# Second attention layer: the last unit's square sums, norms, scores and scaling moved earlier across TensorE, ScalarE and VectorE

A Trainium2 kernel in raw Bass, reviewed for correctness before it was run.

## The reference

~~~python
import numpy as np
import jax
import jax.numpy as jnp
def _softmax(x, axis=-1):
    return jax.nn.softmax(x, axis=axis)
def _gelu(x):
    return jax.nn.gelu(x, approximate=True)
def _silu(x):
    return jax.nn.silu(x)
def _sigmoid(x):
    return jax.nn.sigmoid(x)
def _layernorm(x, axis=-1, eps=1e-05):
    m = jnp.mean(x, axis=axis, keepdims=True)
    v = jnp.var(x, axis=axis, keepdims=True)
    return (x - m) / jnp.sqrt(v + eps)
def _scatter_add(tgt, idx, src, axis=0):
    return tgt.at[idx].add(src)
def _segment_sum(src, seg, n):
    return jax.ops.segment_sum(src, seg, n)
kernel_name = 'mk_flamingo_gated_d2_seqx_r8_bb069c'
def setup_inputs(seed: int=0):
    np.random.seed(seed)
    _w = jnp.asarray
    def _rec_inputs():
        import jax
        import jax.numpy as jnp
        _rk = jax.random.key(seed)
        x = -0.0003929 + 0.9999 * jax.random.normal(jax.random.fold_in(_rk, 1), (16, 64, 512), jnp.float32)
        _lenS = 64 - jax.random.randint(jax.random.fold_in(_rk, 7), (16,), 0, max(1, 64 // 4) + 1, jnp.int32)
        _lenS2 = 64 - jax.random.randint(jax.random.fold_in(_rk, 8), (16,), 0, max(1, 64 // 4) + 1, jnp.int32)
        _ctx_4096P = jax.random.normal(jax.random.fold_in(_rk, 11), (16, 16, 512), jnp.float32)
        _ctx_4096c = jax.random.dirichlet(jax.random.fold_in(_rk, 511), 0.3 * jnp.ones((16,), jnp.float32), (16, 64))
        _ctx_4096t = jnp.einsum('bsk,bkd->bsd', _ctx_4096c, _ctx_4096P)
        _ctx_4096t = _ctx_4096t * jax.lax.rsqrt(jnp.mean(jnp.square(_ctx_4096t)) + 1e-12) * 0.953939
        ctx_4096 = 2.81802e-05 + 1.00001 * (_ctx_4096t + 0.3 * jax.random.normal(jax.random.fold_in(_rk, 611), (16, 64, 512), jnp.float32))
        pos_BxS2 = jnp.broadcast_to(jnp.arange(64, dtype=jnp.int32), (16, 64))
        _validS = jnp.arange(64)[None, :] < _lenS[:, None]
        _validS2 = jnp.arange(64)[None, :] < _lenS2[:, None]
        _causal = jnp.tril(jnp.ones((64, 64), dtype=bool))
        mask_BxSxS2_ik0 = jnp.where(jnp.broadcast_to(_validS2[:, None, :], (16, 64, 64)), 0, 1).astype(jnp.int32)
        mask_1x1xSxS2_ff0 = jnp.where(jnp.ones((1, 1, 64, 64), dtype=bool), 0.0, -1000000000.0).astype(jnp.float32)
        _g = jax.random.normal(jax.random.fold_in(_rk, 9001), (2, 2), jnp.float32)
        _g = jnp.sign(_g) * jnp.maximum(jnp.abs(_g), 1.0) + (_g == 0) * 1.0
        g_xattn = _g[0]
        g_ffn = _g[1]
        return (x, ctx_4096, pos_BxS2, mask_BxSxS2_ik0, mask_1x1xSxS2_ff0, g_xattn, g_ffn)
    x, ctx_4096, pos_BxS2, mask_BxSxS2_ik0, mask_1x1xSxS2_ff0, g_xattn, g_ffn = _rec_inputs()
    def _L0_xattn_setup():
        import jax, jax.numpy as jnp
        import numpy as np
        B, S, E = (2, 256, 512)
        H, KVH, D = (32, 8, 128)
        GROUPS = H // KVH
        MAX_POS = 512
        ROPE_THETA = 10000.0
        def _rope_tables(max_pos, dim, theta):
            inv_freq = 1.0 / theta ** (jnp.arange(0, dim, 2, dtype=jnp.float32) / dim)
            t = jnp.arange(max_pos, dtype=jnp.float32)
            freqs = jnp.einsum('i,j->ij', t, inv_freq)
            emb = jnp.concatenate([freqs, freqs], axis=-1)
            return (jnp.cos(emb), jnp.sin(emb))
        def _rotate_half(x):
            x1, x2 = (x[..., :x.shape[-1] // 2], x[..., x.shape[-1] // 2:])
            return jnp.concatenate([-x2, x1], axis=-1)
        key = jax.random.key(seed)
        ks = jax.random.split(key, 8)
        scale_w = 1.0 / np.sqrt(E)
        query = jax.random.normal(ks[0], (B, S, E), dtype=jnp.float32)
        k_in = jax.random.normal(ks[1], (B, S, E), dtype=jnp.float32)
        v_in = jax.random.normal(ks[2], (B, S, E), dtype=jnp.float32)
        position_ids = jnp.broadcast_to(jnp.arange(S, dtype=jnp.int64), (B, S))
        src_mask = jnp.tril(jnp.ones((S, S), dtype=jnp.int32))
        src_mask = jnp.broadcast_to(src_mask, (B, S, S))
        Wq = jax.random.normal(ks[3], (E, H * D), dtype=jnp.float32) * scale_w
        Wk = jax.random.normal(ks[4], (E, KVH * D), dtype=jnp.float32) * scale_w
        Wv = jax.random.normal(ks[5], (E, KVH * D), dtype=jnp.float32) * scale_w
        Wo = jax.random.normal(ks[6], (H * D, E), dtype=jnp.float32) * scale_w
        return {'query': query, 'key': k_in, 'value': v_in, 'position_ids': position_ids, 'src_mask': src_mask, 'Wq': Wq, 'Wk': Wk, 'Wv': Wv, 'Wo': Wo}
    _L0_xattn_all = _L0_xattn_setup()
    _L0_xattn_in = {k: v for k, v in _L0_xattn_all.items() if k in ('Wq', 'Wk', 'Wv', 'Wo')}
    del _L0_xattn_all
    def _L0_ffn_setup():
        import jax, jax.numpy as jnp
        import numpy as np
        NUM_EXPERTS = 16
        TOP_K = 2
        INTER = 56
        key = jax.random.key(seed)
        k1, k2, k3, k4, k5 = jax.random.split(key, 5)
        B, S, H = (4, 256, 512)
        scale = 0.02
        return {'hid': jax.random.normal(k1, (B, S, H), dtype=jnp.float32), 'gate_w': jax.random.normal(k2, (NUM_EXPERTS, H), dtype=jnp.float32) * scale, 'u': jax.random.normal(k3, (NUM_EXPERTS * INTER, H), dtype=jnp.float32) * scale, 'g': jax.random.normal(k4, (NUM_EXPERTS * INTER, H), dtype=jnp.float32) * scale, 'd': jax.random.normal(k5, (H, NUM_EXPERTS * INTER), dtype=jnp.float32) * scale}
    _L0_ffn_all = _L0_ffn_setup()
    _L0_ffn_in = {k: v for k, v in _L0_ffn_all.items() if k in ('gate_w', 'u', 'g', 'd')}
    del _L0_ffn_all
    def _L1_xattn_setup():
        import jax, jax.numpy as jnp
        import numpy as np
        B, Q, K, D = (1, 128, 6404, 512)
        H, KVH, HD = (32, 8, 128)
        GROUPS = H // KVH
        EPS = 1e-05
        def _rmsnorm(x, w):
            xf = x.astype(jnp.float32)
            var = jnp.mean(xf * xf, axis=-1, keepdims=True)
            return (xf * jax.lax.rsqrt(var + EPS)).astype(x.dtype) * w
        key = jax.random.key(seed)
        ks = jax.random.split(key, 8)
        s = 0.02
        return {'hidden_states': jax.random.normal(ks[0], (B, Q, D), jnp.float32), 'cross_attention_states': jax.random.normal(ks[1], (B, K, D), jnp.float32), 'attention_mask': jnp.zeros((B, 1, Q, K), jnp.float32), 'Wq': jax.random.normal(ks[2], (H * HD, D), jnp.float32) * s, 'Wk': jax.random.normal(ks[3], (KVH * HD, D), jnp.float32) * s, 'Wv': jax.random.normal(ks[4], (KVH * HD, D), jnp.float32) * s, 'Wo': jax.random.normal(ks[5], (D, H * HD), jnp.float32) * s, 'q_norm_w': jnp.ones((HD,), jnp.float32), 'k_norm_w': jnp.ones((HD,), jnp.float32)}
    _L1_xattn_all = _L1_xattn_setup()
    _L1_xattn_in = {k: v for k, v in _L1_xattn_all.items() if k in ('Wq', 'Wk', 'Wv', 'Wo', 'q_norm_w', 'k_norm_w')}
    del _L1_xattn_all
    def _L1_ffn_setup():
        import jax, jax.numpy as jnp
        import numpy as np
        LORA_R = 16
        SCALE = 16.0 / np.sqrt(16.0)
        NUM_EXPERTS = 4
        TOP_K = 2
        IN_F = 512
        OUT_F = 512
        key = jax.random.key(seed)
        k_x, k_a, k_b, k_r = jax.random.split(key, 4)
        x = jax.random.normal(k_x, (2, 256, IN_F), dtype=jnp.float32)
        A = jax.random.normal(k_a, (NUM_EXPERTS, LORA_R, IN_F), dtype=jnp.float32) * (1.0 / np.sqrt(IN_F))
        B = jax.random.normal(k_b, (NUM_EXPERTS, OUT_F, LORA_R), dtype=jnp.float32) * 0.02
        Wr = jax.random.normal(k_r, (NUM_EXPERTS, IN_F), dtype=jnp.float32) * 0.02
        return {'x': x, 'A': A, 'B': B, 'Wr': Wr}
    _L1_ffn_all = _L1_ffn_setup()
    _L1_ffn_in = {k: v for k, v in _L1_ffn_all.items() if k in ('A', 'B', 'Wr')}
    del _L1_ffn_all
    return {'x': x, 'ctx_4096': ctx_4096, 'pos_BxS2': pos_BxS2, 'mask_BxSxS2_ik0': mask_BxSxS2_ik0, 'mask_1x1xSxS2_ff0': mask_1x1xSxS2_ff0, 'g_xattn': g_xattn, 'g_ffn': g_ffn, 'L0_xattn_Wq': _L0_xattn_in['Wq'], 'L0_xattn_Wk': _L0_xattn_in['Wk'], 'L0_xattn_Wv': _L0_xattn_in['Wv'], 'L0_xattn_Wo': _L0_xattn_in['Wo'], 'L0_ffn_gate_w': _L0_ffn_in['gate_w'], 'L0_ffn_u': _L0_ffn_in['u'], 'L0_ffn_g': _L0_ffn_in['g'], 'L0_ffn_d': _L0_ffn_in['d'], 'L1_xattn_Wq': _L1_xattn_in['Wq'], 'L1_xattn_Wk': _L1_xattn_in['Wk'], 'L1_xattn_Wv': _L1_xattn_in['Wv'], 'L1_xattn_Wo': _L1_xattn_in['Wo'], 'L1_xattn_q_norm_w': _L1_xattn_in['q_norm_w'], 'L1_xattn_k_norm_w': _L1_xattn_in['k_norm_w'], 'L1_ffn_A': _L1_ffn_in['A'], 'L1_ffn_B': _L1_ffn_in['B'], 'L1_ffn_Wr': _L1_ffn_in['Wr']}
def reference(x, ctx_4096, pos_BxS2, mask_BxSxS2_ik0, mask_1x1xSxS2_ff0, g_xattn, g_ffn, L0_xattn_Wq, L0_xattn_Wk, L0_xattn_Wv, L0_xattn_Wo, L0_ffn_gate_w, L0_ffn_u, L0_ffn_g, L0_ffn_d, L1_xattn_Wq, L1_xattn_Wk, L1_xattn_Wv, L1_xattn_Wo, L1_xattn_q_norm_w, L1_xattn_k_norm_w, L1_ffn_A, L1_ffn_B, L1_ffn_Wr):
    import jax
    import jax.numpy as jnp
    def _L0_xattn_ref(query, key, value, position_ids, src_mask, Wq, Wk, Wv, Wo):
        import jax, jax.numpy as jnp
        import numpy as np
        B, S, E = (2, 256, 512)
        H, KVH, D = (32, 8, 128)
        GROUPS = H // KVH
        MAX_POS = 512
        ROPE_THETA = 10000.0
        def _rope_tables(max_pos, dim, theta):
            inv_freq = 1.0 / theta ** (jnp.arange(0, dim, 2, dtype=jnp.float32) / dim)
            t = jnp.arange(max_pos, dtype=jnp.float32)
            freqs = jnp.einsum('i,j->ij', t, inv_freq)
            emb = jnp.concatenate([freqs, freqs], axis=-1)
            return (jnp.cos(emb), jnp.sin(emb))
        def _rotate_half(x):
            x1, x2 = (x[..., :x.shape[-1] // 2], x[..., x.shape[-1] // 2:])
            return jnp.concatenate([-x2, x1], axis=-1)
        nb, q_len, _ = query.shape
        q = (query @ Wq).reshape(nb, q_len, H, D).transpose(0, 2, 1, 3)
        k = (key @ Wk).reshape(nb, q_len, KVH, D).transpose(0, 2, 1, 3)
        v = (value @ Wv).reshape(nb, q_len, KVH, D).transpose(0, 2, 1, 3)
        cos_t, sin_t = _rope_tables(MAX_POS, D, ROPE_THETA)
        cos = cos_t[position_ids][:, None]
        sin = sin_t[position_ids][:, None]
        q = q * cos + _rotate_half(q) * sin
        k = k * cos + _rotate_half(k) * sin
        k = jnp.repeat(k, GROUPS, axis=1)
        v = jnp.repeat(v, GROUPS, axis=1)
        scores = jnp.einsum('bhqd,bhkd->bhqk', q, k) / jnp.sqrt(jnp.float32(D))
        mask = src_mask[:, None]
        scores = jnp.where(mask == 0, jnp.float32(-1000000000.0), scores)
        attn = jax.nn.softmax(scores, axis=-1)
        x = jnp.einsum('bhqk,bhkd->bhqd', attn, v)
        x = x.transpose(0, 2, 1, 3).reshape(nb, q_len, H * D)
        return x @ Wo
    def _L0_ffn_ref(hid, gate_w, u, g, d):
        import jax, jax.numpy as jnp
        import numpy as np
        NUM_EXPERTS = 16
        TOP_K = 2
        INTER = 56
        B, S, H = hid.shape
        x = hid.reshape(-1, H)
        bs = x.shape[0]
        logits = x @ gate_w.T
        probs = jax.nn.softmax(logits.astype(jnp.float32), axis=-1)
        vals, idx = jax.lax.top_k(probs, TOP_K)
        vals = vals / jnp.sum(vals, axis=-1, keepdims=True)
        rows = jnp.arange(bs)[:, None]
        w = jnp.zeros((bs, NUM_EXPERTS), dtype=jnp.float32).at[rows, idx].set(vals)
        w = w.astype(x.dtype)
        gate_out = (x @ g.T).reshape(bs, NUM_EXPERTS, INTER)
        up_out = (x @ u.T).reshape(bs, NUM_EXPERTS, INTER)
        h = jax.nn.silu(gate_out) * up_out
        d_r = d.reshape(H, NUM_EXPERTS, INTER)
        out = jnp.einsum('bei,hei,be->bh', h, d_r, w)
        return out.reshape(B, S, H)
    def _L1_xattn_ref(hidden_states, cross_attention_states, attention_mask, Wq, Wk, Wv, Wo, q_norm_w, k_norm_w):
        import jax, jax.numpy as jnp
        import numpy as np
        B, Q, K, D = (1, 128, 6404, 512)
        H, KVH, HD = (32, 8, 128)
        GROUPS = H // KVH
        EPS = 1e-05
        def _rmsnorm(x, w):
            xf = x.astype(jnp.float32)
            var = jnp.mean(xf * xf, axis=-1, keepdims=True)
            return (xf * jax.lax.rsqrt(var + EPS)).astype(x.dtype) * w
        bsz, q_len, _ = hidden_states.shape
        kv_len = cross_attention_states.shape[1]
        q = (hidden_states @ Wq.T).reshape(bsz, q_len, H, HD).transpose(0, 2, 1, 3)
        k = (cross_attention_states @ Wk.T).reshape(bsz, kv_len, KVH, HD).transpose(0, 2, 1, 3)
        v = (cross_attention_states @ Wv.T).reshape(bsz, kv_len, KVH, HD).transpose(0, 2, 1, 3)
        q = _rmsnorm(q, q_norm_w)
        k = jnp.repeat(k, GROUPS, axis=1)
        v = jnp.repeat(v, GROUPS, axis=1)
        k = _rmsnorm(k, k_norm_w)
        scale = 1.0 / np.sqrt(HD)
        scores = jnp.einsum('bhqd,bhkd->bhqk', q, k) * scale
        scores = scores + attention_mask[:, :, :, :kv_len]
        probs = jax.nn.softmax(scores.astype(jnp.float32), axis=-1).astype(q.dtype)
        out = jnp.einsum('bhqk,bhkd->bhqd', probs, v)
        out = out.transpose(0, 2, 1, 3).reshape(bsz, q_len, H * HD)
        return out @ Wo.T
    def _L1_ffn_ref(x, A, B, Wr):
        import jax, jax.numpy as jnp
        import numpy as np
        LORA_R = 16
        SCALE = 16.0 / np.sqrt(16.0)
        NUM_EXPERTS = 4
        TOP_K = 2
        IN_F = 512
        OUT_F = 512
        orig_shape = x.shape
        flat = x.reshape(-1, orig_shape[-1])
        logits = flat @ Wr.T
        topk_vals, topk_idx = jax.lax.top_k(logits, TOP_K)
        T = flat.shape[0]
        neg_inf = jnp.finfo(logits.dtype).min
        sparse = jnp.full_like(logits, neg_inf)
        rows = jnp.arange(T)[:, None]
        sparse = sparse.at[rows, topk_idx].set(topk_vals)
        gates = jax.nn.softmax(sparse, axis=-1)
        mid = jnp.einsum('tf,erf->ter', flat, A)
        all_deltas = jnp.einsum('ter,eor->teo', mid, B) * SCALE
        delta = jnp.sum(gates[:, :, None] * all_deltas, axis=1)
        return delta.reshape(*orig_shape[:-1], -1)
    x = x + jnp.tanh(g_xattn[0]) * _L0_xattn_ref(_layernorm(x, axis=-1), ctx_4096, ctx_4096, pos_BxS2, mask_BxSxS2_ik0, L0_xattn_Wq, L0_xattn_Wk, L0_xattn_Wv, L0_xattn_Wo)
    x = x + jnp.tanh(g_ffn[0]) * _L0_ffn_ref(_layernorm(x, axis=-1), L0_ffn_gate_w, L0_ffn_u, L0_ffn_g, L0_ffn_d)
    x = x + jnp.tanh(g_xattn[1]) * _L1_xattn_ref(_layernorm(x, axis=-1), ctx_4096, mask_1x1xSxS2_ff0, L1_xattn_Wq, L1_xattn_Wk, L1_xattn_Wv, L1_xattn_Wo, L1_xattn_q_norm_w, L1_xattn_k_norm_w)
    x = x + jnp.tanh(g_ffn[1]) * _L1_ffn_ref(_layernorm(x, axis=-1), L1_ffn_A, L1_ffn_B, L1_ffn_Wr)
    return x
_drawn_inputs = setup_inputs
def setup_inputs(seed=0):
    import zlib
    import numpy as np
    out = dict(_drawn_inputs(seed))
    spreads = {'g_ffn': (-1.0, 0.6), 'L1_xattn_q_norm_w': (1.0, 0.6), 'L1_xattn_k_norm_w': (1.0, 0.6)}
    factors = {'L0_ffn_gate_w': 8.0, 'L0_ffn_u': 8.0, 'L0_ffn_g': 8.0, 'L0_ffn_d': 8.0}
    for name, (base, spread) in spreads.items():
        noise = np.random.default_rng([zlib.crc32(name.encode()), seed]).standard_normal(out[name].shape)
        drawn = base * np.exp(spread * noise) if base else spread * noise
        out[name] = jnp.asarray(drawn.astype(out[name].dtype))
    for name, factor in factors.items():
        out[name] = (out[name] * factor).astype(out[name].dtype)
    return out
~~~

## The kernel before

This version passed the check below.

Parts that the change does not touch are left out, as marked.

~~~python
from contextlib import ExitStack
import concourse.bass as bass
import numpy as np
from concourse import mybir
P = 128
B, S, E = 16, 64, 512
T = B * S
NT = T // P
KC = E // P
H, G, D = 32, 8, 128
J = H // G
GB = 4
NB = G // GB
BW = GB * D
HALF = T // 2
PAIRS = NT // 2
JS = J * S
SC = PAIRS * JS
QB = 32
NQ = SC // QB
MAX_POS, THETA = 512, 10000.0
NX, INTER = 16, 56
FI = NX * INTER
FT = FI // P
FH = FI // 2
XH = NX // 2
LX, LR, LO = 4, 16, 512
LM = LX * LR
LORA_SCALE = 16.0 / float(np.sqrt(16.0))
EPS = 1e-5
MASKED = -1000000000.0
BIG = 3.0e38
TAKEN, NO_MATCH = 3.3e38, 3.2e38
F32 = mybir.dt.float32
FR = mybir.dt.float32r
I32 = mybir.dt.int32
ALU = mybir.AluOpType
ACT = mybir.ActivationFunctionType
AX = mybir.AxisListType.X
# ... lines 40 to 45 left out
def build(nc, x, ctx_in, pos, mask0, mask1, g_xattn, g_ffn, Wq0, Wk0, Wv0, Wo0, gate_w, up_w, glu_w, down_w,
          Wq1, Wk1, Wv1, Wo1, q_norm, k_norm, lora_a, lora_b, lora_r, rope_q_table, rope_k_table, out):
    stack = ExitStack()
    class Stage:
        def __init__(self, name, again=None, earlier=None):
            self.name, self.made, self.earlier = name, again.made if again else {}, earlier or {}
        def __getitem__(self, what):
            if what not in self.made:
                self.made[what] = stack.enter_context(nc.semaphore(f"{self.name}_{what}"))
# ... lines 55 to 57 left out
    def alloc(where, *buffers):
        return [where.enter_context(nc.sbuf_tensor(n, shape, dt)) for n, shape, dt in buffers]
    with stack:
        ps_q = [stack.enter_context(nc.psum_tensor(f"ps_q{i}", [P, 512], F32)) for i in range(2)]
        ps_s = stack.enter_context(nc.psum_tensor("ps_s", [P, SC], F32))
        ps_b = [stack.enter_context(nc.psum_tensor(f"ps_b{i}", [P, 512], F32)) for i in range(4)]
# ... lines 64 to 72 left out
        kT_dram = nc.dram_tensor("kT_spill", [2, G, P, T], F32, kind="Internal").ap()
        v_hi_dram = nc.dram_tensor("v_hi_spill", [2, G, P, T], F32, kind="Internal").ap()
        v_lo_dram = nc.dram_tensor("v_lo_spill", [2, G, P, T], F32, kind="Internal").ap()
# ... lines 76 to 160 left out
        WQ, WK, WV, WO = [Wq0, Wq1], [Wk0, Wk1], [Wv0, Wv1], [Wo0, Wo1]
# ... lines 162 to 176 left out
        HALVES = ((0, PAIRS), (PAIRS, NT))
        PARTS = ((0, PAIRS), (PAIRS, NT - 1), (NT - 1, NT))
# ... lines 179 to 186 left out
        def ln_norm(dve, c, i):
# ... lines 188 to 191 left out
            nc.vector.tensor_scalar(ln_buf[:, i % 2, :], x_sb[:, i, :], ln_mv[:, i, 0:1], ln_rs_sb[:, i:i + 1],
                                    ALU.subtract, ALU.mult).then_inc(c["normed"], 1)
        def ln_turn(pe, c, i):
            pe.wait_ge(*c("normed", i + 1))
# ... lines 196 to 249 left out
        def prep_dve(dve):
# ... lines 251 to 253 left out
            dve.wait_ge(c["pos_ok"], 1)
            nc.vector.tensor_scalar(pos_t[:, :], pos_f[:, :], 0.0, float(MAX_POS), ALU.is_lt, ALU.mult).then_inc(c["pos_ok"], 1)
            dve.wait_ge(c["pos_ok"], 2)
            nc.vector.tensor_tensor(pos_f[:, :], pos_f[:, :], pos_t[:, :], ALU.add).then_inc(c["pos_ok"], 1)
# ... lines 258 to 484 left out
        def kv_dve(dve):
# ... lines 486 to 488 left out
            for cb in range(NB):
# ... lines 490 to 498 left out
                for i in range(NT):
# ... lines 500 to 507 left out
                    for u in range(2):
                        nc.vector.tensor_tensor(t1[:, :, u, :], key[:, :, u, :], cos, ALU.mult).then_inc(c["k_cos"], 1)
                    nc.vector.scalar_tensor_tensor(t2[:, :, 0, :], key[:, :, 1, :], -1.0, sin, ALU.mult, ALU.mult).then_inc(c["k_cos"], 1)
                    nc.vector.tensor_tensor(t2[:, :, 1, :], key[:, :, 0, :], sin, ALU.mult).then_inc(c["k_read0"], 1)
                for i in range(NT):
                    values_lo(0, i)
# ... lines 514 to 517 left out
                for i in range(NT):
# ... lines 519 to 524 left out
                    nc.vector.tensor_tensor(k_t1[:, i % 2, :].rearrange("p (g d) -> p g d", g=GB), ps_q[i % 2].rearrange("p (g d) -> p g d", g=GB),
                                            wide(k_ss[:, 2, :], D), ALU.mult).then_inc(c["k_done1"], 1)
                    if 2 <= i < 2 + KC:
                        weights_lo(3, i - 2)
# ... lines 529 to 541 left out
        def att_load_wq(sp, lay, g):
            if lay == 0:
                view = Wq0.rearrange("(k p) (g n) -> g p k n", p=P, g=G)[g]
            else:
                view = Wq1.rearrange("(g j p) e -> g p j e", p=P, g=G)[g]
            sp.dma_start(wq_raw[:, :, :], view).then_inc(att[lay]["wq_in"], 16)
# ... lines 548 to 560 left out
        def att_wq_high(act, lay, g, j):
            c = att[lay]
            if lay:
                act.wait_ge(*c("wq_t", 4 * g + j + 1))
                src = ps_q[j % 2].rearrange("p (k d) -> p k d", k=KC)
            else:
                act.wait_ge(*c("wq_in", 16 * (g + 1)))
                if not (isinstance(g, int) and g == 0):
                    act.wait_ge(*c("q_done", 8 * g - J + j + 1))
                src = wq_raw[:, :, j * D:(j + 1) * D]
            nc.scalar.activation(wq_hi[:, :, j * D:(j + 1) * D], src, ACT.Copy).then_inc(c["wq_hi"], 1)
        def att_wq_low(pool, lay, g, j):
            c = att[lay]
            pool.wait_ge(*c("wq_hi", 4 * g + j + 1))
            nc.gpsimd.tensor_tensor(wq_lo[:, :, j * D:(j + 1) * D], wq_raw[:, :, j * D:(j + 1) * D],
                                    wq_hi[:, :, j * D:(j + 1) * D].bitcast(F32), ALU.subtract).then_inc(c["wq_lo"], 1)
        def att_wq_low_turned(dve, g, j):
            c = att[1]
            dve.wait_ge(*c("wq_hi", 4 * g + j + 1))
            nc.vector.tensor_tensor(wq_lo[:, :, j * D:(j + 1) * D], ps_q[j % 2].rearrange("p (k d) -> p k d", k=KC),
                                    wq_hi[:, :, j * D:(j + 1) * D].bitcast(F32), ALU.subtract).then_inc(c["wq_lo"], 1)
        def att_wq_split(sp, lay, n):
            sp.wait_ge(*att[lay]("wq_hi", 4 * n))
            sp.wait_ge(*att[lay]("wq_lo", 4 * n))
        def first_scores(lay, g, h):
            return lay == 0 and isinstance(g, int) and (g, h) == (0, 1)
        def second_first_scores(lay, g, h):
            return lay == 1 and isinstance(g, int) and (g, h) == (0, 1)
        def att_mask(eng, lay, u, h):
            c = att[lay]
            if lay == 0:
                if isinstance(u, int) and u == 0:
                    eng.wait_ge(*c("masks", 2))
                eng.wait_ge(*c("s_kept", u + 1))
                sc = s_sb.rearrange("p (t j n) -> p t j n", t=PAIRS, j=J)
                m = offset0[:, h, :, :, :].rearrange("p t a k -> p t (a k)").unsqueeze(2).to_broadcast([P, PAIRS, J, S])
            else:
                eng.wait_ge(*c("s_turned", u + 1))
                sc = s_sb.rearrange("p (n k) -> p n k", k=S)
                m = mask1_sb.rearrange("p a k -> p (a k)").unsqueeze(1).to_broadcast([P, PAIRS * J, S])
            eng.tensor_tensor(sc, sc, m, ALU.add).then_inc(c["s_masked"], 1)
        def att_shift(eng, lay, u):
            c = att[lay]
            eng.wait_ge(*c("s_max", u + 1))
            sc = s_sb.rearrange("p (n k) -> p n k", k=QB)
            eng.tensor_tensor(sc, sc, wide(mx_c[:, :], QB), ALU.subtract).then_inc(c["s_shifted"], 1)
        def att_normalise(eng, lay, u):
            c = att[lay]
            eng.wait_ge(*c("p_rec", u + 1))
            pr = p_sb.rearrange("p (n k) -> p n k", k=QB)
            eng.tensor_tensor(pr, pr, wide(p_rec[:, :], QB), ALU.mult).then_inc(c["p_normed"], 1)
        def att_probs_low(eng, lay, u):
            c = att[lay]
            eng.wait_ge(*c("p_hi", u + 1))
            eng.tensor_tensor(p_lo[:, :], pT[:, :], p_hi[:, :].bitcast(F32), ALU.subtract).then_inc(c["p_lo"], 1)
        def att_sync(sp, lay):
            c = att[lay]
            def load_wo(g):
                if lay == 0:
                    view = Wo0.rearrange("(g j p) e -> g p j e", p=P, g=G)[g]
                else:
                    view = Wo1.rearrange("(k p) (g n) -> g p k n", p=P, g=G)[g]
                sp.dma_start(wo_raw[:, :, :], view).then_inc(c["wo_in"], 16)
# ... lines 624 to 631 left out
            if lay == 0:
                sp.wait_ge(kv["k_spilled"], 16 * 2 * NB)
                sp.wait_ge(kv["v_spilled"], 16 * 2 * GB * 2 * NB)
            else:
                sp.wait_ge(moe["u_done"], 2 * NT)
            load_k(0, 0)
# ... lines 638 to 650 left out
            if lay == 0:
                moe_load_g(sp)
            else:
                lora_load(sp)
            if lay:
                att_wq_split(sp, lay, 1)
                att_load_wq(sp, lay, 1)
            sp.wait_ge(*c("scored", 1))
            load_k(1, 0)
            att_wq_split(sp, lay, 2)
            att_load_wq(sp, lay, 2)
            def steady(g, wq, k):
                wo_split(g)
                load_wo(g)
                sp.wait_ge(*c("scored", 2 * g))
                load_k(g, 1)
                if k:
                    sp.wait_ge(*c("scored", 2 * g + 1))
                    load_k(g + 1, 0)
                sp.wait_ge(*c("o_done", 8 * g))
# ... lines 671 to 678 left out
        LN_BESIDE = {0: (0, 1), 1: (2, 3), 2: (), 3: ()}
# ... lines 680 to 689 left out
        def att_pe(pe, lay, beside):
            c = att[lay]
            def project(g, h, j):
# ... lines 693 to 697 left out
                if not (isinstance(g, int) and n < 2):
                    pe.wait_ge(*c("q_rot" if lay else "q_read", n - 1))
                for k in range(KC):
                    last = three(ps_q[j % 2][:, :], wq_hi[:, k, j * D:(j + 1) * D], wq_lo[:, k, j * D:(j + 1) * D],
                                 hT_hi[:, k, h * HALF:(h + 1) * HALF], hT_lo[:, k, h * HALF:(h + 1) * HALF], k == 0, k == KC - 1)
                last.then_inc(c["q_done"], 1)
            def square_sums(u, h):
                pe.wait_ge(*c("q_sq", 4 * u + 4))
                if isinstance(u, int) and u == 0:
                    pe.wait_ge(*lns[2]("lo", NT))
                else:
                    pe.wait_ge(*c("s_scaled", u))
                for t in range(PAIRS):
                    for par in range(2):
                        b = (2 * t + par) * S
                        last = nc.tensor.matmul(ps_s[par * S:(par + 1) * S, t * JS:(t + 1) * JS], ones[:, :], q_sq[:, :, b:b + S],
                                                start=True, stop=True)
                last.then_inc(c["ssq"], 1)
            def score(u, h, g):
                pe.wait_ge(*c("q_rot", 4 * u + 4))
                pe.wait_ge(*c(f"k_in{h}", 16 * (g + 1)))
                if lay:
                    pe.wait_ge(*c("r_ln", u + 1))
                elif not (isinstance(u, int) and u == 0):
                    pe.wait_ge(*c("s_turned", u))
                for t in range(PAIRS):
                    for par in range(2):
                        b = (2 * t + par) * S
                        last = nc.tensor.matmul(ps_s[par * S:(par + 1) * S, t * JS:(t + 1) * JS], kT[:, h, b:b + S], qT[:, h, :, b:b + S],
                                                start=True, stop=True)
                last.then_inc(c["scored"], 1)
            def values(u, h, g):
                pe.wait_ge(*c("p_hi", u + 1))
                pe.wait_ge(*c("p_lo", u + 1))
                pe.wait_ge(*c("v_in", 32 * (g + 1)))
                if not (isinstance(u, int) and u == 0):
                    pe.wait_ge(*c("y_added", 4 * u))
                if lay and h == 0:
# ... lines 736 to 758 left out
            def wo_turn(g):
                pe.wait_ge(*c("wo_in", 16 * (g + 1)))
                if not (isinstance(g, int) and g == 0):
                    pe.wait_ge(*c("y_added", 8 * g))
                for j in range(J):
# ... lines 764 to 766 left out
            def step(g, h, do_project, do_score, do_finish, next_wq):
                us, up = 2 * g + h - 1, 2 * g + h - 2
                if do_score and lay and not (isinstance(g, int) and (g, h) == (1, 0)):
                    square_sums(us, 1 - h)
                at_first = lay and isinstance(g, int) and (g, h) == (0, 0)
                if do_project:
                    project(g, h, 0)
                if first_scores(lay, g, h):
                    project(g, h, 1)
                if do_score:
                    score(us, 1 - h, g if h else g - 1)
                if lay and do_finish and h == 0:
                    wo_turn(g - 1)
                if do_project:
                    if not first_scores(lay, g, h):
                        project(g, h, 1)
                    if at_first:
                        ln_turn(pe, lns[2], PAIRS)
                        ln_turn(pe, lns[2], PAIRS + 1)
                    project(g, h, 2)
                    if at_first:
                        ln_turn(pe, lns[2], PAIRS + 2)
                        ln_turn(pe, lns[2], PAIRS + 3)
                if do_finish:
                    values(up, h, g - 1)
                if do_project:
                    project(g, h, 3)
                for t in range(PAIRS):
                    if lay and next_wq:
                        att_wq_turn(pe, g + 1, t)
                    if second_first_scores(lay, g, h) and t == 1:
                        square_sums(us + 1, 1)
                    if do_finish:
                        project_out(up, h, g - 1, t)
            if lay == 0:
                pe.wait_ge(*lns[0]("lo", NT))
                pe.wait_ge(kv["v_lo"], 2 * NT * NB)
            else:
                pe.wait_ge(*lns[2]("lo", PAIRS))
            att_steps(pe, step)
            last = 2 * G - 1
            if lay:
                square_sums(last, 1)
                wo_turn(G - 1)
            score(last, 1, G - 1)
            beside(0, -1)
            for h in range(2):
                values(last - 1 + h, h, G - 1)
                for t in range(PAIRS):
                    project_out(last - 1 + h, h, G - 1, t)
                    for i in LN_BESIDE[t] if h else ():
                        ln_turn(pe, lns[2 * lay + 1], i)
                    beside(h, t)
        def att_act(act, lay, beside):
            c = att[lay]
            def wo_high(g, j):
                if lay:
                    act.wait_ge(*c("wo_t", 4 * g + j + 1))
                    src = ps_b[j][:, :]
                else:
                    act.wait_ge(*c("wo_in", 16 * (g + 1)))
                    if not (isinstance(g, int) and g == 0):
                        act.wait_ge(*c("y_done", 8 * g))
                    src = wo_raw[:, j, :]
                nc.scalar.activation(wo_hi[:, j, :], src, ACT.Copy).then_inc(c["wo_hi"], 1)
            def queries(u, h, j):
                act.wait_ge(*c("q_done", 4 * u + j + 1))
                if j == 0 and not (isinstance(u, int) and u == 0):
                    act.wait_ge(*c("ssq", u))
                nc.scalar.activation(q_sq[:, j, :], ps_q[j % 2][:, :], ACT.Square).then_inc(c["q_sq"], 1)
                nc.scalar.activation(qT[:, h, j, :], ps_q[j % 2][:, :], ACT.Copy, scale=qk_w[:, 0:1]).then_inc(c["q_rot"], 1)
            def norms(u):
                act.wait_ge(*c("ssq", u + 1))
                if not (isinstance(u, int) and u == 0):
                    act.wait_ge(*c("s_scaled", u))
                nc.scalar.activation(r_q[:, :], ps_s[:, :], ACT.Ln, bias=eps_rms[:, 0:1]).then_inc(c["r_ln"], 1)
                act.wait_ge(*c("r_ln", u + 1))
                nc.scalar.activation(r_q[:, :], r_q[:, :], ACT.Exp, bias=zero_b[:, 0:1], scale=-0.5).then_inc(c["r_q"], 1)
            def exponentials(u):
                act.wait_ge(*c("s_shifted", u + 1))
                nc.scalar.activation(p_sb[:, :], s_sb[:, :], ACT.Exp, bias=zero_b[:, 0:1]).then_inc(c["p_exp"], 1)
            def probs_high(u):
                act.wait_ge(*c("p_turned", u + 1))
                if not (isinstance(u, int) and u == 0):
                    act.wait_ge(*c("o_done", 4 * u))
                nc.scalar.activation(p_hi[:, :], pT[:, :], ACT.Copy).then_inc(c["p_hi"], 1)
# ... lines 853 to 857 left out
            def step(g, h, do_project, do_score, do_finish, next_wq):
                uq, us, up = 2 * g + h, 2 * g + h - 1, 2 * g + h - 2
                if do_score and lay:
                    norms(us)
                if do_finish and h == 0 and lay == 0 and not (isinstance(g, int) and g == 1):
                    for j in range(J):
                        wo_high(g - 1, j)
                for j in range(J):
                    if first_scores(lay, g, h):
                        wo_high(0, j)
                    if j == 3 and do_finish:
                        for n in range(4):
                            out_high(up, n)
                    if second_first_scores(lay, g, h) and j == 3:
                        exponentials(us)
                    if do_project and lay:
                        queries(uq, h, j)
                        if isinstance(g, int) and (g, h) == (0, 0) and j in (1, 2):
                            ln_high(act, lns[2], PAIRS + 2 * j - 2)
                            ln_high(act, lns[2], PAIRS + 2 * j - 1)
                    if next_wq and lay == 0 and j < 3:
                        att_wq_high(act, lay, g + 1, j)
                    if j == 0 and do_finish and h == 0 and lay:
                        for jj in range(J):
                            wo_high(g - 1, jj)
                if next_wq and lay:
                    att_wq_high(act, lay, g + 1, 0)
                if do_score and not second_first_scores(lay, g, h):
                    exponentials(us)
                if next_wq:
                    for j in (1, 2) if lay else (3,):
                        att_wq_high(act, lay, g + 1, j)
                if do_score:
                    probs_high(us)
                if next_wq and lay:
                    att_wq_high(act, lay, g + 1, 3)
            if lay:
                act.wait_ge(*c("qk_w", 1))
            att_steps(act, step)
            last = 2 * G - 1
            if lay:
                norms(last)
            for j in range(J):
                wo_high(G - 1, j)
            beside(0, -1)
            for n in range(4):
                out_high(last - 1, n)
            exponentials(last)
            beside(0, 0)
            probs_high(last)
            beside(0, 1)
            beside(0, 2)
            beside(0, 3)
            for n in range(4):
                out_high(last, n)
            ln_sd(act, lns[2 * lay + 1], 0)
            for t in range(PAIRS):
                for i in LN_BESIDE[t]:
                    ln_high(act, lns[2 * lay + 1], i)
                beside(1, t)
        def att_pool(pool, lay):
            c = att[lay]
            def wo_low(g, j):
                pool.wait_ge(*c("wo_hi", 4 * g + j + 1))
                nc.gpsimd.tensor_tensor(wo_lo[:, j, :], wo_raw[:, j, :], wo_hi[:, j, :].bitcast(F32), ALU.subtract).then_inc(c["wo_lo"], 1)
            def rotate(u, h, j):
                pool.wait_ge(*c("q_read", 4 * u + j + 1))
                nc.gpsimd.tensor_tensor(qT[:, h, j, :], q_t1[:, j % 2, :], q_t2[:, j % 2, :], ALU.add).then_inc(c["q_rot"], 1)
            def step(g, h, do_project, do_score, do_finish, next_wq):
# ... lines 927 to 930 left out
                def split(wo, wq):
                    if lay == 0:
                        for j in wo if do_finish and h == 0 and not (isinstance(g, int) and g == 1) else ():
                            wo_low(g - 1, j)
                        for j in wq if next_wq else ():
                            att_wq_low(pool, lay, g + 1, j)
                if first_scores(lay, g, h):
# ... lines 938 to 944 left out
                    for j in range(J):
                        wo_low(0, j)
                    return
                if second_first_scores(lay, g, h):
                    return
                split((0, 1), ())
                added(0)
# ... lines 952 to 966 left out
            if lay:
                pool.wait_ge(*c("mask_in", 16 * 4))
            att_steps(pool, step)
            if lay == 0:
                step(G, 0, False, False, True, False)
                att_normalise(pool, lay, 2 * G - 1)
                att_probs_low(pool, lay, 2 * G - 1)
        def att_dve(dve, lay, beside):
            c = att[lay]
            def wo_low(g, j):
                dve.wait_ge(*c("wo_hi", 4 * g + j + 1))
                nc.vector.tensor_tensor(wo_lo[:, j, :], ps_b[j][:, :], wo_hi[:, j, :].bitcast(F32), ALU.subtract).then_inc(c["wo_lo"], 1)
            def rotate(u, h, j):
                n = 4 * u + j
                dve.wait_ge(*c("q_done", n + 1))
                if not (isinstance(u, int) and n < 2):
                    dve.wait_ge(*c("q_rot", n - 1))
                tok = slice(h * HALF, (h + 1) * HALF)
                half = D // 2
                nc.vector.tensor_tensor(q_t1[:, j % 2, :], ps_q[j % 2][:, :], cos_q[:, tok], ALU.mult).then_inc(c["q_cos"], 1)
                nc.vector.tensor_tensor(q_t2[0:half, j % 2, :], ps_q[j % 2][half:D, :], sin_q[half:D, tok], ALU.mult).then_inc(c["q_cos"], 1)
                nc.vector.tensor_tensor(q_t2[half:D, j % 2, :], ps_q[j % 2][0:half, :], sin_q[0:half, tok], ALU.mult).then_inc(c["q_read"], 1)
            def masks():
                dve.wait_ge(*c("mask_in", 16 * 4 * 2 * 2))
                nc.vector.tensor_scalar(keep0[:, :], mask_i[:, :], 0.0, None, ALU.not_equal).then_inc(c["masks"], 1)
                nc.vector.tensor_scalar(offset0[:, :], mask_i[:, :], 0.0, MASKED, ALU.is_equal, ALU.mult).then_inc(c["masks"], 1)
                dve.wait_ge(*c("masks", 2))
            def turn_scores(u, h):
                dve.wait_ge(*c("scored", u + 1))
                src = ps_s[:, :]
                if lay:
                    dve.wait_ge(*c("r_q", u + 1))
                    nc.vector.tensor_tensor(p_sb[:, :], ps_s[:, :], r_q[:, :], ALU.mult).then_inc(c["s_scaled"], 1)
                    dve.wait_ge(*c("s_scaled", u + 1))
                    src = p_sb[:, :]
                nc.vector.transpose(s_sb[:, :], src).then_inc(c["s_turned"], 1)
                if lay == 0:
                    dve.wait_ge(*c("s_turned", u + 1))
                    sc = s_sb.rearrange("p (t j n) -> p t j n", t=PAIRS, j=J)
                    m = keep0[:, h, :, :, :].rearrange("p t a k -> p t (a k)").unsqueeze(2).to_broadcast([P, PAIRS, J, S])
                    nc.vector.tensor_tensor(sc, sc, m, ALU.mult).then_inc(c["s_kept"], 1)
            def across(dst, src):
                for k in range(4):
                    last = nc.vector.tensor_copy(dst[k * QB:(k + 1) * QB, :], src[(k ^ 1) * QB:((k ^ 1) + 1) * QB, :])
                return last
            def maxima(u):
                dve.wait_ge(*c("s_masked", u + 1))
                nc.vector.tensor_reduce(mx_a[:, :], s_sb.rearrange("p (n k) -> p n k", k=QB), AX, ALU.max).then_inc(c["mx_part"], 1)
                dve.wait_ge(*c("mx_part", u + 1))
                across(mx_b, mx_a).then_inc(c["mx_other"], 1)
                dve.wait_ge(*c("mx_other", u + 1))
                nc.vector.tensor_tensor(mx_c[:, :], mx_a[:, :], mx_b[:, :], ALU.max).then_inc(c["s_max"], 1)
            def sums(u):
                dve.wait_ge(*c("p_exp", u + 1))
                nc.vector.tensor_reduce(sm_a[:, :], p_sb.rearrange("p (n k) -> p n k", k=QB), AX, ALU.add).then_inc(c["sm_part"], 1)
                dve.wait_ge(*c("sm_part", u + 1))
                across(sm_b, sm_a).then_inc(c["sm_other"], 1)
                dve.wait_ge(*c("sm_other", u + 1))
                nc.vector.tensor_tensor(sm_c[:, :], sm_a[:, :], sm_b[:, :], ALU.add).then_inc(c["sm_all"], 1)
                dve.wait_ge(*c("sm_all", u + 1))
                nc.vector.reciprocal(p_rec[:, :], sm_c[:, :]).then_inc(c["p_rec"], 1)
            def turn_probs(u):
                dve.wait_ge(*c("p_normed", u + 1))
                nc.vector.transpose(pT[:, :], p_sb[:, :]).then_inc(c["p_turned"], 1)
            def out_low(u, n):
                half, par = divmod(n, 2)
# ... lines 1033 to 1036 left out
            def add_output(u, h, t):
                n = 4 * u + t
                dve.wait_ge(*c("y_done", n + 1))
                if not (isinstance(u, int) and u == 0):
                    dve.wait_ge(*c("y_added", 4 * u))
                i = h * PAIRS + t
                nc.vector.scalar_tensor_tensor(x_sb[:, i, :], ps_b[t][:, :], gates[:, lay:lay + 1], x_sb[:, i, :],
                                               ALU.mult, ALU.add).then_inc(c["y_added"], 1)
            def step(g, h, do_project, do_score, do_finish, next_wq):
                uq, us, up = 2 * g + h, 2 * g + h - 1, 2 * g + h - 2
# ... lines 1047 to 1054 left out
                if first_scores(lay, g, h):
# ... lines 1056 to 1067 left out
                    att_probs_low(dve, lay, us)
                    return
                if second_first_scores(lay, g, h):
                    turn_scores(us, 1 - h)
# ... lines 1072 to 1082 left out
                    end(3)
                    return
                if not (isinstance(g, int) and (g, h) == (1, 0)):
                    rotated(0)
                if lay == 0 and isinstance(g, int) and (g, h) == (0, 0):
# ... lines 1088 to 1096 left out
                    out_low(up, 0)
                    out_low(up, 1)
                if do_score:
                    maxima(us)
                if do_finish:
                    out_low(up, 2)
                    out_low(up, 3)
                rotated(3)
                end(0)
                if do_score:
                    sums(us)
                end(1)
                end(2)
                if do_score:
                    turn_probs(us)
                end(3)
            if lay:
                dve.wait_ge(*c("qk_in", 32))
                nc.vector.tensor_tensor(qk_w[:, :], qk_in[:, 0:1], qk_in[:, 1:2], ALU.mult).then_inc(c["qk_w"], 1)
                ln_stat(dve, lns[2], NT - 1, lambda i: (moe["x_added"], i + 1))
                ln_rs(dve, lns[2], 1)
                ln_second(dve, lns[2], lambda i: None)
            att_steps(dve, step)
            last, ln = 2 * G - 1, lns[2 * lay + 1]
            added = lambda i: c("y_added", 2 * (G - 1) * PAIRS + i + 1)
            beside(0, -2)
            if lay:
                for j in range(J):
                    wo_low(G - 1, j)
            turn_scores(last, 1)
            if lay:
                att_mask(dve, lay, last, 1)
            out_low(last - 1, 0)
            out_low(last - 1, 1)
            if lay == 0:
                att_mask(dve, lay, last, 1)
            maxima(last)
            out_low(last - 1, 2)
            out_low(last - 1, 3)
            att_shift(dve, lay, last)
            if lay:
                add_output(last - 1, 0, 0)
                sums(last)
                att_normalise(dve, lay, last)
                add_output(last - 1, 0, 1)
                turn_probs(last)
                add_output(last - 1, 0, 2)
                att_probs_low(dve, lay, last)
                add_output(last - 1, 0, 3)
                beside(0, -1)
                ln_stat(dve, ln, 0, added)
                ln_stat(dve, ln, 1, added)
            else:
                beside(0, -1)
                sums(last)
# ... lines 1152 to 1192 left out
        TURNS = {(0, -1): (0, 1), (0, 0): (2, 3), (0, 1): (4,), (0, 2): (5,), (0, 3): (6, 7),
                 (1, 0): (8,), (1, 1): (9, 10), (1, 2): (11, 12), (1, 3): (13, 14)}
        def turn_bank(m):
            return ps_b[2 + m % 2] if turns[m][0] == "d" else ps_q[m % 2]
        def turned(m):
            w, n = turns[m]
            bank = turn_bank(m)
            view = bank.rearrange("p (k i) -> p k i", k=KC)
            if w == "r":
                return rT_hi[:, :, 0:NX], rT_lo[:, :, 0:NX], view[:, :, 0:NX]
            if w == "d":
                return dT_hi[:, n, :], dT_lo[:, n, :], bank[:, :]
            hi, lo = {"g": (gT_hi, gT_lo), "u": (uT_hi, uT_lo)}[w]
            return hi[:, :, n * P:(n + 1) * P], lo[:, :, n * P:(n + 1) * P], view
        def turn_pe(pe, m):
            c = moe
# ... lines 1209 to 1418 left out
        def moe_pool(pool):
# ... lines 1420 to 1426 left out
            def weigh(i, half):
# ... lines 1428 to 1431 left out
                nc.gpsimd.tensor_tensor(hid[:, half * FH:(half + 1) * FH].rearrange("p (e n) -> p e n", e=XH),
                                        gated_values(i)[:, half, :].rearrange("p (e n) -> p e n", e=XH), wide(w, INTER), ALU.mult).then_inc(c["hid"], 1)
            def tile(i, r, after):
                if after:
# ... lines 1436 to 1451 left out
        def moe_dve(dve):
            c = moe
            def gated(i, half):
                dve.wait_ge(c["silu"], 2 * i + half + 1)
                dve.wait_ge(c["u_done"], 2 * i + half + 1)
                if not (isinstance(i, int) and i < 2):
                    before = 0 if isinstance(i, int) and i == 2 else i - 1
                    dve.wait_ge(c["hid"], 2 * before + half + 1)
                nc.vector.tensor_tensor(gated_values(i)[:, half, :], ps_b[half][:, 0:FH], sg[:, half, :], ALU.mult).then_inc(c["gu"], 1)
            def hidden_lo(i):
                for b, (n0, n1) in enumerate(((0, 4), (4, FT))):
# ... lines 1463 to 1465 left out
            def add_output(i, r):
                dve.wait_ge(c["down"], i + 1)
                xi = x_sb[:, bass.ds(i, 1), :].rearrange("p o e -> p (o e)")
                nc.vector.scalar_tensor_tensor(xi, ps_b[2 + r][:, :], gates[:, 2:3], xi, ALU.mult, ALU.add).then_inc(c["x_added"], 1)
            def tile(i, r):
                gated(i, 0)
# ... lines 1472 to 1498 left out
            dve.wait_ge(c["route"], 3)
            nc.vector.tensor_tensor(x_p[:, :, :], x_ex[:, :, :], wide(x_rec[:, :], NX), ALU.mult).then_inc(c["route"], 1)
            dve.wait_ge(c["route"], 4)
            for i in range(NT):
# ... lines 1503 to 1515 left out
            dve.wait_ge(c["route"], 9 + 2 * NT)
            nc.vector.tensor_tensor(x_w[:, :, :], x_p[:, :, :], wide(x_rec[:, :], NX), ALU.mult).then_inc(c["x_w"], 1)
            gated(1, 1)
            for m in (20, 21):
# ... lines 1520 to 1563 left out
        LN = LM + LX
# ... lines 1565 to 1671 left out
        def lora_dve(dve):
            c = lora
            steps = 7 + 2 * PAIRS
            def route(h):
# ... lines 1676 to 1691 left out
                dve.wait_ge(c["route"], done + 3 + 2 * PAIRS)
                nc.vector.tensor_scalar(l_rep[:, own, :], l_rep[:, own, :], TAKEN, -BIG, ALU.is_lt, ALU.mult).then_inc(c["route"], 1)
                nc.vector.tensor_tensor(l_lg[:, own, 0:LX], l_lg[:, own, 0:LX], wide(l_mx[:, own], LX), ALU.subtract).then_inc(c["l_lg"], 1)
                dve.wait_ge(c["route"], done + 4 + 2 * PAIRS)
                dve.wait_ge(c["l_lg"], 2 * h + 1)
                nc.vector.tensor_tensor(l_lg[:, own, 0:LX], l_lg[:, own, 0:LX], l_rep[:, own, 0:LX], ALU.add).then_inc(c["l_lg"], 1)
            def gate(h):
# ... lines 1699 to 1705 left out
                dve.wait_ge(c["route"], done + 2)
                nc.vector.tensor_tensor(l_ex[:, own, :], l_ex[:, own, :], wide(l_rec[:, own], LX), ALU.mult).then_inc(c["route"], 1)
                dve.wait_ge(c["route"], done + 3)
                for e in range(LX):
                    last = nc.vector.tensor_tensor(l_m[:, own, e, :], mid[:, :, e * LR:(e + 1) * LR], wide(l_ex[:, own, e], LR), ALU.mult)
                    last.then_inc(c["gated" if e == LX - 1 else "gating"], 1)
            def mid_low(h):
                dve.wait_ge(c["mT_hi"], h + 1)
                nc.vector.tensor_tensor(mT_lo[:, h * HALF:(h + 1) * HALF], ps_q[h][0:LM, :], mT_hi[:, h * HALF:(h + 1) * HALF].bitcast(F32),
                                        ALU.subtract).then_inc(c["mT_lo"], 1)
            def add_output(i):
                dve.wait_ge(c["delta"], i + 1)
                nc.vector.scalar_tensor_tensor(x_sb[:, i, :], delta_banks[i % 4][:, :], gates[:, 3:4], x_sb[:, i, :],
                                               ALU.mult, ALU.add).then_inc(c["x_added"], 1)
            ln_norm(dve, lns[3], NT - 2)
            ln_rs(dve, lns[3], 2, PARTS)
# ... lines 1722 to 1778 left out
_INS = ["x", "ctx_4096", "pos_BxS2", "mask_BxSxS2_ik0", "mask_1x1xSxS2_ff0", "g_xattn", "g_ffn", "L0_xattn_Wq", "L0_xattn_Wk",
        "L0_xattn_Wv", "L0_xattn_Wo", "L0_ffn_gate_w", "L0_ffn_u", "L0_ffn_g", "L0_ffn_d", "L1_xattn_Wq", "L1_xattn_Wk", "L1_xattn_Wv",
        "L1_xattn_Wo", "L1_xattn_q_norm_w", "L1_xattn_k_norm_w", "L1_ffn_A", "L1_ffn_B", "L1_ffn_Wr"]
def kernel(**inputs):
# ... lines 1783 to 1786 left out
    for name in _INS:
        a = np.ascontiguousarray(inputs[name])
        arrays[f"in_{name}"] = a
        args.append(nc.dram_tensor(f"in_{name}", a.shape, mybir.dt.from_np(a.dtype), kind="ExternalInput").ap())
    for name, table in zip(("rope_q_table", "rope_k_table"), rope_constants()):
        arrays[name] = table
        args.append(nc.dram_tensor(name, table.shape, F32, kind="ExternalInput").ap())
    args.append(nc.dram_tensor("out", (B, S, E), F32, kind="ExternalOutput").ap())
# ... lines 1795 to 1798 left out
~~~

## The change

The change shortens the tail of the second attention layer. The square sums of the last unit move into the last step, after the first output projection, and ScalarE computes the matching norms right after that step's exponentials. TensorE can then issue the last scores before it turns the last output weights. VectorE scales those scores through a separate `scale_scores` before its output-weight work, so `turn_scores` only has to transpose them.

~~~diff
--- before.py
+++ after.py
@@ -585,8 +585,10 @@
         def first_scores(lay, g, h):
             return lay == 0 and isinstance(g, int) and (g, h) == (0, 1)
         def second_first_scores(lay, g, h):
             return lay == 1 and isinstance(g, int) and (g, h) == (0, 1)
+        def last_step(lay, g, h):
+            return lay == 1 and isinstance(g, int) and (g, h) == (G - 1, 1)
         def att_mask(eng, lay, u, h):
             c = att[lay]
             if lay == 0:
                 if isinstance(u, int) and u == 0:
@@ -797,19 +799,20 @@
                     if second_first_scores(lay, g, h) and t == 1:
                         square_sums(us + 1, 1)
                     if do_finish:
                         project_out(up, h, g - 1, t)
+                    if last_step(lay, g, h) and t == 0:
+                        square_sums(us + 1, 1)
             if lay == 0:
                 pe.wait_ge(*lns[0]("lo", NT))
                 pe.wait_ge(kv["v_lo"], 2 * NT * NB)
             else:
                 pe.wait_ge(*lns[2]("lo", PAIRS))
             att_steps(pe, step)
             last = 2 * G - 1
+            score(last, 1, G - 1)
             if lay:
-                square_sums(last, 1)
                 wo_turn(G - 1)
-            score(last, 1, G - 1)
             beside(0, -1)
             for h in range(2):
                 values(last - 1 + h, h, G - 1)
                 for t in range(PAIRS):
@@ -883,8 +886,10 @@
                 if next_wq and lay:
                     att_wq_high(act, lay, g + 1, 0)
                 if do_score and not second_first_scores(lay, g, h):
                     exponentials(us)
+                if last_step(lay, g, h):
+                    norms(us + 1)
                 if next_wq:
                     for j in (1, 2) if lay else (3,):
                         att_wq_high(act, lay, g + 1, j)
                 if do_score:
@@ -894,10 +899,8 @@
             if lay:
                 act.wait_ge(*c("qk_w", 1))
             att_steps(act, step)
             last = 2 * G - 1
-            if lay:
-                norms(last)
             for j in range(J):
                 wo_high(G - 1, j)
             beside(0, -1)
             for n in range(4):
@@ -990,14 +993,19 @@
                 dve.wait_ge(*c("mask_in", 16 * 4 * 2 * 2))
                 nc.vector.tensor_scalar(keep0[:, :], mask_i[:, :], 0.0, None, ALU.not_equal).then_inc(c["masks"], 1)
                 nc.vector.tensor_scalar(offset0[:, :], mask_i[:, :], 0.0, MASKED, ALU.is_equal, ALU.mult).then_inc(c["masks"], 1)
                 dve.wait_ge(*c("masks", 2))
+            def scale_scores(u):
+                dve.wait_ge(*c("scored", u + 1))
+                dve.wait_ge(*c("r_q", u + 1))
+                nc.vector.tensor_tensor(p_sb[:, :], ps_s[:, :], r_q[:, :], ALU.mult).then_inc(c["s_scaled"], 1)
             def turn_scores(u, h):
-                dve.wait_ge(*c("scored", u + 1))
                 src = ps_s[:, :]
-                if lay:
-                    dve.wait_ge(*c("r_q", u + 1))
-                    nc.vector.tensor_tensor(p_sb[:, :], ps_s[:, :], r_q[:, :], ALU.mult).then_inc(c["s_scaled"], 1)
+                if lay == 0:
+                    dve.wait_ge(*c("scored", u + 1))
+                else:
+                    if not (isinstance(u, int) and u == 2 * G - 1):
+                        scale_scores(u)
                     dve.wait_ge(*c("s_scaled", u + 1))
                     src = p_sb[:, :]
                 nc.vector.transpose(s_sb[:, :], src).then_inc(c["s_turned"], 1)
                 if lay == 0:
@@ -1120,8 +1128,9 @@
             last, ln = 2 * G - 1, lns[2 * lay + 1]
             added = lambda i: c("y_added", 2 * (G - 1) * PAIRS + i + 1)
             beside(0, -2)
             if lay:
+                scale_scores(last)
                 for j in range(J):
                     wo_low(G - 1, j)
             turn_scores(last, 1)
             if lay:
~~~

## The check

The check is the build for the chip, then a run in the instruction-level simulator with its race detector on. The run must end, and the outputs must be finite and agree with the reference within bounds. The ways it can end:

A. it passes
B. a data race: two accesses to the same memory (SBUF, PSUM or DRAM) that nothing orders, a PSUM bank conflict among them
C. a semaphore race: a wait that different increments can meet, or an increment or clear that is not ordered with a wait and can change what the wait sees
D. deadlock or hang: instructions wait on each other for ever, whether the build finds the cycle, the simulator stops, or the run times out
E. NaN or inf turns up in an output or on the way
F. wrong values: finite, but they differ from the reference by more than the check allows
G. a read of memory that was never written or still holds another tile's data, or an access out of bounds
H. the build refuses the kernel: no space, an operand or instruction that the hardware rules do not allow, or a check of the builder such as low-precision accumulation
I. the chip stops the program with an error

## The review, before the run

Numbers: G = 8, so `last` = 15. Step (7,1) has `us` = 14, `up` = 13, `us + 1` = 15.

**Emission counts.** The old tail calls `square_sums(last, 1)` and `norms(last)` are gone, and each is issued once under `last_step`. `turn_scores` skips scaling only for u = 15, where `scale_scores(last)` supplies it. `ssq`, `r_ln`, `r_q`, `scored` and `s_scaled` therefore each still reach 16. This needs the last step to be called with a Python integer g. `next_wq` must be a constant false there, so it is very likely peeled, but `att_steps` is not shown.

**Deadlock.**
- `square_sums(15)` waits for `q_sq` 64. ScalarE's `queries(15, 1, 3)` provides it before `exponentials(14)`.
- It also waits for `s_scaled` 15, from VectorE's `turn_scores(14)`.
- `norms(15)` waits for `ssq` 16. `project_out(13, ..., 0)`, which precedes it on TensorE, needs the high and low parts of output 13, and neither lies behind `norms(15)`.
- `probs_high(14)` waits for `p_turned` 15. VectorE reaches that after `end(2)`, and the remaining projections do not need `p_hi` 15.
- `score(15)` before `wo_turn(7)` needs only `q_rot` 64, `k_in1` 128 and `r_ln` 16.

No cycle found.

**`ps_s`.** Scores 14 are read by the scaling, `s_scaled` 15 gates the square sums, `ssq` 16 gates Ln, `r_ln` 16 gates scores 15, and `scored` 16 gates the scaling. This is a complete chain with no bank conflict.

**`r_q`.** Ln(15) waits for `s_scaled` 15, so the old reader is finished. VectorE waits for `r_q` 16. Safe.

**`q_sq`, `qT`, `kT`.** Their waits are kept and there are no later writers in this layer. Safe.

**`ps_b` and output weights.** `wo_turn(7)` still waits for `y_added` 56. `wo_high` waits for `wo_t`, which follows the last reading projection on in-order TensorE. Safe.

**`s_sb`, `pT`.** VectorE waited for `p_exp` 15 before writing `s_sb` again. `pT` is rewritten only after ScalarE and TensorE have passed unit 14. Safe.

**`p_sb`, the place that deserves the least trust.** `turn_probs(14)` reads it with `nc.vector.transpose(pT[:, :], p_sb[:, :])`. The next write is `nc.vector.tensor_tensor(p_sb[:, :], ps_s[:, :], r_q[:, :], ALU.mult)` for unit 15, also on VectorE. Three paths ordered them before the change:
- `r_q` 16 came from `norms(15)`, issued after `probs_high(14)`, which waits for `p_turned` 15.
- `scored` 16 came after `wo_turn(7)`, which waits for `y_added` 56. VectorE signals that after `turn_probs(14)`.
- `wo_low` waited for `wo_hi`, which also follows `probs_high(14)`.

All three are gone for this write. `norms(us + 1)` now precedes `probs_high(us)`, `score(last, ...)` precedes `wo_turn`, and `scale_scores(last)` precedes `wo_low`.

The waits left between the two accesses are `y_done` 56 and `y_added` 52 in `end(3)`, then `scored` 16 and `r_q` 16. None implies `p_turned` 15. `beside(0, -2)` is hidden and might contain a covering wait, but nothing shown says so.

Only VectorE program order remains. The Trainium skill's page "VectorE: DVE Perf Modes" says that the drain does not make a same-engine read-after-write safe without a semaphore. This case is write-after-read with at least one other VectorE instruction between, which in-order execution probably protects on the chip. The check's detector must accept program order as an ordering for it. The kernel's own style waits on same-engine semaphores throughout, for example `dve.wait_ge(*c("s_scaled", u + 1))`, and no shown line leaves such a pair unordered. A wait on `p_turned` for unit 14 would close the gap.

**Numerics, shapes, space.** The same operations run on the same operands with no new buffers. Values are unchanged if the order holds.

Chances: A 0.41, B 0.48, C 0.03, D 0.05, E 0.005, F 0.01, G 0.005, H 0.01, I 0.00.

Forecast: B

## The result

The version failed with a data race.

~~~text
RaceCondition: Single-core race (core 0)
WRITE(p_sb) without proper synchronization with prior op READ(p_sb) which is DVE instruction #1370, but this WRITE is only synchronized with DVE instructions through #1367.
Prior Instruction I-8852 : DVE StreamTranspose wait:S[att_p_normed]>=31 out=[dt.float32@pT_set:[[1024, 128], [1, 1024]]] in=[dt.float32@p_sb_set:[[1024, 128], [1, 1024]]]  update:S[att_p_turned]++1
Current Instruction I-8863 : DVE TensorTensor wait:S[att_r_q]>=16 out=[dt.float32@p_sb_set:[[1024, 128], [1, 1024]]] in=[dt.float32@ps_s_set:[[1024, 128], [1, 1024]], dt.float32@r_q_set:[[1024, 128], [1, 1024]]] op=AluOpType.mult  update:S[att_s_scaled]++1
~~~

## The repair

A later version passed the same check. Against the failing version:

~~~diff
--- before.py
+++ after.py
@@ -991,18 +991,20 @@
                 nc.vector.tensor_tensor(q_t2[half:D, j % 2, :], ps_q[j % 2][0:half, :], sin_q[0:half, tok], ALU.mult).then_inc(c["q_read"], 1)
             def masks():
                 dve.wait_ge(*c("mask_in", 16 * 4 * 2 * 2))
                 nc.vector.tensor_scalar(keep0[:, :], mask_i[:, :], 0.0, None, ALU.not_equal).then_inc(c["masks"], 1)
                 nc.vector.tensor_scalar(offset0[:, :], mask_i[:, :], 0.0, MASKED, ALU.is_equal, ALU.mult).then_inc(c["masks"], 1)
                 dve.wait_ge(*c("masks", 2))
             def scale_scores(u):
                 dve.wait_ge(*c("scored", u + 1))
                 dve.wait_ge(*c("r_q", u + 1))
+                if isinstance(u, int) and u == 2 * G - 1:
+                    dve.wait_ge(*c("p_turned", u))
                 nc.vector.tensor_tensor(p_sb[:, :], ps_s[:, :], r_q[:, :], ALU.mult).then_inc(c["s_scaled"], 1)
             def turn_scores(u, h):
                 src = ps_s[:, :]
                 if lay == 0:
                     dve.wait_ge(*c("scored", u + 1))
                 else:
                     if not (isinstance(u, int) and u == 2 * G - 1):
                         scale_scores(u)
                     dve.wait_ge(*c("s_scaled", u + 1))
~~~

## Why

**The fault.** In the second attention layer, `p_sb` holds a unit's probabilities. VectorE reads them in `turn_probs`, with `nc.vector.transpose(pT[:, :], p_sb[:, :])`. The same buffer then receives the next unit's scaled scores, through `nc.vector.tensor_tensor(p_sb[:, :], ps_s[:, :], r_q[:, :], ALU.mult)`. This is a write after a read on one engine, and after the change no semaphore orders the pair for the last unit.

**Which trip.** With G = 8, `last` is 15. The write waits for `S[att_r_q]>=16`, which is `dve.wait_ge(*c("r_q", u + 1))` with u = 15. The read waits for `S[att_p_normed]>=31`. The second layer appears to count on from the first: 16 units there plus 15 gives 31, so the read belongs to unit 14. The lines that add the offset are left out, but the numbers fit.

**How the order was lost.** Before the change, three paths led from the read to the write, none of them a wait on `p_turned` at the write itself.

- ScalarE ran `probs_high(14)`, which waits for the unit's `p_turned`, inside the last step. It ran `norms(last)` only after `att_steps`, so `r_q` 16 implied the transpose was done. The new `norms(us + 1)` stands before `probs_high(us)`.
- TensorE ran `wo_turn(G - 1)` before `score(last, 1, G - 1)`. `wo_turn` waits for the outputs of unit 13, and VectorE appears to add the last of these in `end(3)`, whose body is left out, after the transpose of unit 14. The two calls have changed places.
- VectorE ran `wo_low(G - 1, j)` before the scaling. That waits for `wo_hi`, which ScalarE issues after `probs_high(14)`. Now `scale_scores(last)` stands first.

What still precedes the write is `scored` 16 and `r_q` 16. Neither depends on the transpose any more. The detector says so: the read is DVE instruction #1370, and the write is "only synchronized with DVE instructions through #1367".

Earlier units keep their cover. `norms(us)` opens each scoring step, after the `probs_high` of the step before; step (0, 1) scores unit 0, which has no earlier unit in this layer. The simulator reported no conflict there before stopping at this one.

**The repair.** Two lines are added to `scale_scores`:

`if isinstance(u, int) and u == 2 * G - 1:`
`dve.wait_ge(*c("p_turned", u))`

With u = 15 the wait asks for the increment that the transpose of unit 14 makes on completion. VectorE cannot start the write until that increment has arrived. This is a real ordering of the two accesses and does not merely quiet the check. It cannot deadlock, because the increment comes from an instruction earlier in VectorE's own queue. The guard only confines the wait to the moved unit.

The repair changes nothing else. The early `square_sums`, the early `norms`, the scores before `wo_turn` and the scaling before `wo_low` all stay, and that version passed. The moves therefore pass this check once this wait is present.

**Not settled.** Which instruction #1367 is, and which wait covers it, cannot be counted out because the bodies of `end` and of parts of `step` are left out. Whether restoring just one of the three old paths would have been enough was not run.

## On a chip

Nothing shown settles it. The Trainium skill's page "VectorE: DVE Perf Modes" measures stale data for a same-engine read after a write with no semaphore between adjacent instructions. This fault is a write after a read, with an output addition apparently between the two, and no page or run shows such a pair going wrong.

## The review in hindsight

The forecast of B was right and named the exact pair. The deciding step was to list, for `p_sb`, every path that had ordered `turn_probs(14)` before the scaling of unit 15, and to test each against the new order: "All three are gone for this write." It then checked that `scored` 16 and `r_q` 16 do not imply `p_turned` 15, which is what the detector reported. The wait it proposed on `p_turned` for unit 14 is the repair that passed.

It left A at 0.41 because the detector might have accepted program order on VectorE, and because `beside(0, -2)` could have held a covering wait. The run answers both: the detector did not accept program order, and no hidden wait covered the pair. The counts in the review omit the offset carried from the first layer, so its `p_turned` 15 is presumably 31 in the machine. That does not affect the argument.

## What to carry to other kernels

When work is moved earlier, list for each buffer it writes the previous readers, and find the wait that proves each reader finished. Such proofs can be indirect, through another engine's order of issue, and moving two or three calls can remove all of them at once. Two instructions on VectorE are no exception: this race detector does not take VectorE program order as ordering a write after a read. Where the indirect path goes, add a direct wait on the reader's own semaphore.
